# A change to a kernel

A Trainium2 kernel in raw Bass. Each change is traced through the code before it is run; then its result is given, and at the end why.

## The inputs

From the reference program:

~~~python
kernel_name = 'mk_pixart_seq_d2_seqx_r2_0ed7fa'
~~~

The reference program's inputs, by name, type and shape:

~~~text
x: float32 [8, 224, 512]
cond_1024: float32 [8, 512]
ctx_1024: float32 [8, 750, 512]
L0_xcond_ln1_w: float32 [1024, 512]
L0_xcond_ln1_b: float32 [1024]
L0_xcond_ln2_w: float32 [1024, 512]
L0_xcond_ln2_b: float32 [1024]
L0_xcond_ln3_w: float32 [1024, 512]
L0_xcond_ln3_b: float32 [1024]
L0_xcond_qkv_w: float32 [1536, 512]
L0_xcond_sa_out_w: float32 [512, 512]
L0_xcond_q_w: float32 [512, 512]
L0_xcond_k_w: float32 [512, 512]
L0_xcond_v_w: float32 [512, 512]
L0_xcond_ca_out_w: float32 [512, 512]
L0_xcond_ffn_w1: float32 [2048, 512]
L0_xcond_ffn_b1: float32 [2048]
L0_xcond_ffn_w2: float32 [512, 2048]
L0_xcond_ffn_b2: float32 [512]
L1_xcond_W_mod: float32 [512, 3072]
L1_xcond_b_mod: float32 [3072]
L1_xcond_W_qkv: float32 [512, 1536]
L1_xcond_b_qkv: float32 [1536]
L1_xcond_W_proj: float32 [512, 512]
L1_xcond_b_proj: float32 [512]
L1_xcond_W_qc: float32 [512, 512]
L1_xcond_b_qc: float32 [512]
L1_xcond_W_kvc: float32 [512, 1024]
L1_xcond_b_kvc: float32 [1024]
L1_xcond_W_cproj: float32 [512, 512]
L1_xcond_b_cproj: float32 [512]
L1_xcond_W_mlp1: float32 [512, 2048]
L1_xcond_b_mlp1: float32 [2048]
L1_xcond_W_mlp2: float32 [2048, 512]
L1_xcond_b_mlp2: float32 [512]
~~~

## The kernel

This version passes the check below. Parts that the changes do not touch are left out, as marked.

~~~python
from contextlib import ExitStack
import numpy as np
import concourse.bass as bass
from concourse import mybir
F32 = mybir.dt.float32
F32R = mybir.dt.float32r
BF16 = mybir.dt.bfloat16
ALU = mybir.AluOpType
ACT = mybir.ActivationFunctionType
AX = mybir.AxisListType
B, N, D = 8, 224, 512
NC = 750
H, HD = 16, 32
FF = 2048
P = 128
KT = D // P
TT, TP = 2, 112
HG = P // HD
NG = H // HG
SCALE = HD ** -0.5
STACK = 3 * HD
STACKM = STACK + 2
CHUNK = 1024
SWAP = [(i + HD // 2) % HD for i in range(HD)]
CREDIT = 16
class Tally:
    def __init__(self, sem):
        self.sem, self.base, self.per = sem, CREDIT, 0
    def at(self, rnd, n):
        rnd, ahead = rnd if isinstance(rnd, tuple) else (rnd, 0)
        return rnd * self.per + (self.base + ahead * self.per + n)
class Signals:
    def __init__(self, nc, ctx):
        def new(name):
            self.all[name] = Tally(ctx.enter_context(nc.semaphore(name)))
            return self.all[name]
        self.all = {}
        self.const = new("const")
        self.c_in = new("c_in")
        self.c_silu = new("c_silu")
        self.m_raw0 = new("m_raw0")
        self.m_raw1 = new("m_raw1")
        self.tr_full = new("tr_full")
        self.tr_free = new("tr_free")
        self.mod_rows = new("mod_rows")
        self.gates_out = new("gates_out")
        self.w_raw0 = new("w_raw0")
        self.w_raw1 = new("w_raw1")
        self.w_hi = new("w_hi")
        self.w_lo = new("w_lo")
        self.x_in = new("x_in")
# ... lines 52 to 61 stand in the diff
        self.ln_var = new("ln_var")
        self.rstd = new("rstd")
        self.xn_ready = new("xn_ready")
        self.cstats = new("cstats")
        self.cvar = new("cvar")
        self.crstd = new("crstd")
        self.cn_ready = new("cn_ready")
        self.ctx_full, self.ctx_free = new("ctx_full"), new("ctx_free")
        self.x_full, self.x_free = new("x_full"), new("x_free")
        self.f_full, self.f_free = new("f_full"), new("f_free")
        self.v_full, self.v_free = new("v_full"), new("v_free")
        self.y_full, self.y_free = new("y_full"), new("y_free")
        self.xm_ready = new("xm_ready")
        self.xm_hi = new("xm_hi")
        self.xm_lo = new("xm_lo")
        self.cx_hi = new("cx_hi")
        self.f_cos = new("f_cos")
        self.f_sin = new("f_sin")
        self.f_flat = new("f_flat")
        self.f_hi = new("f_hi")
        self.f_lo = new("f_lo")
        self.max_full = new("max_full")
        self.max_free = new("max_free")
        self.m_rows = new("m_rows")
        self.m_top = new("m_top")
        self.m_ready = new("m_ready")
        self.shift_full = new("shift_full")
        self.shift_free = new("shift_free")
        self.s_full = new("s_full")
# ... lines 91 to 116 left out
def f32(ap):
    return ap.bitcast(F32)
# ... lines 119 to 122 left out
def weight_chunks(w, hi, lo):
    rows, cols = w.shape
    wv = w.rearrange("(k p) n -> p k n", p=P)
    step = next(c for c in (CHUNK, 768, 512) if cols % c == 0)
    return [(wv[:, k, c:c + step], hi[:, k, c:c + step], lo[:, k, c:c + step])
            for k in range(rows // P) for c in range(0, cols, step)]
# ... lines 129 to 144 left out
def modulation(nc, s, t, io):
# ... lines 146 to 149 left out
    NV = len(chunks)
    with ExitStack() as ctx:
        def sb(name, shape, dt=F32):
            return ctx.enter_context(nc.sbuf_tensor(name, shape, dt))
        raw = sb("mod_raw", [P, 2, KT, D])
        cond = sb("cond", [P, 2, KT, B])
        rows = sb("mod_rows_sb", [B, NV, D])
        bias = sb("mod_bias", [B, NV, D])
        ps_rows = ctx.enter_context(nc.psum_tensor("ps_rows", [B, 2, D], F32))
        ps_vec = ctx.enter_context(nc.psum_tensor("ps_vec", [P, NV, KT, B], F32))
        s.plan(m_raw0=16 * NV // 2, m_raw1=16 * NV // 2, c_in=32 + 16 * 4, tr_full=NV, tr_free=NV, mod_rows=1,
             const=CONSTS, c_silu=1, gates_out=32)
        block = ctx.enter_context(nc.Block())
        @block.sync
        def _(sp):
# ... lines 165 to 177 left out
            for g, v in enumerate((8, 11)):
                sp.dma_start(io["gates"][g], rows[:, v, :]).then_inc(s.gates_out.sem, 8 * 2)
# ... lines 180 to 185 left out
        def _(pe):
# ... lines 187 to 198 left out
            for v in range(NV):
                for k in range(KT):
                    mm = pe.transpose(ps_vec[:, v, k, :], rows[:, v, k * P:(k + 1) * P], t.ident[0:B, 0:B])
            mm.then_inc(s.mod_rows.sem, 1)
        @block.vector
        def _(dve):
            dve.wait_ge(s.c_in.sem, s.c_in.at(0, 96))
            for i in range(NV):
                dve.wait_ge(s.tr_full.sem, s.tr_full.at(0, i + 1))
                dve.tensor_tensor(rows[:, i, :], ps_rows[:, i % 2, :], bias[:, i, :], ALU.add).then_inc(s.tr_free.sem, 1)
            dve.wait_ge(s.mod_rows.sem, s.mod_rows.at(0, 1))
            for ln, sc, sh in ((0, 0, 1), (1, 2, 3), (2, 4, 5), (3, 7, 6), (5, 10, 9)):
                dve.tensor_scalar(t.mod[:, ln, 0], ps_vec[:, sc], 1.0, None, ALU.add)
                dve.tensor_copy(t.mod[:, ln, 1], ps_vec[:, sh])
# ... lines 213 to 220 left out
def constants(pool, s, t):
    pool.memset(t.ident[:], 0.0).then_inc(s.const.sem, 1)
    pool.wait_ge(s.const.sem, s.const.at(0, 1))
    pool.affine_select(out=t.ident[:], in_=t.ident[:], compare_op=ALU.not_equal, fill=1.0, base=0,
# ... lines 225 to 251 left out
class Attention:
    def __init__(self, cross, layer):
        self.cross, self.layer = cross, layer
        self.keys = NC if cross else N
# ... lines 256 to 258 left out
        self.kcols = [(0, 376), (376, 750)] if cross else [(0, N)]
        self.fu = len(self.kcols) + 1
        self.mu = HG * (4 if cross else 1)
        self.gs = 1 if cross else 2
        self.fills = NG // self.gs // 2
        self.rope = layer == 0
        self.per_kind = dict(ctx=8 * cross, x=2, f=NG * self.fu, v=self.tiles, y=TT)
        body = [w for g in range(NG) for w in self.step(g)] + [(0, ("y", i)) for i in range(TT)]
        self.prologue = self.ring(self.prepare(), [None, None])
        self.rest = self.tail
        before = [(db - 1, e) for db, e in [w for w in body if w[1][0] in self.per_kind][-2:]]
        self.body = self.ring(body, before)
        self.last = self.ring([w for w in body if w[0] == 0], before)
    def nth(self, e):
        return e[1] * self.fu + e[2] if e[0] == "f" else e[1]
    def ring(self, events, before):
        used, out = list(before), []
        for db, e in events:
            if e[0] in self.per_kind:
                if e[0] not in ("f", "v") or e[-1] == 0:
                    used.append((db, e))
                out.append((db, e, len(used) % 2, used[-3]))
            else:
                out.append((db, e, None, None))
        self.tail = used[-2:]
        assert len(used) % 2 == 0
        return out
    def f(self, g, u):
        return [("f", g, u, k) for k in range(KT)]
    def v(self, *tiles):
        return [("v", i, k) for i in tiles for k in range(KT)]
    def prepare(self):
        m = [("m", 0, u) for u in range(self.mu)]
        half = self.mu // 2
        out = [("cln",)] * self.cross + [("ctx", i) for i in range(8 if self.cross else 0)]
        out += [("ln",)] + [("x", i) for i in range(2)]
        def group(g):
            fs = [self.f(g, u) for u in range(self.fu)]
            hs = [[("h", g, u)] for u in range(self.fu)]
            if self.cross:
# ... lines 299 to 305 stand in the diff
    def step(self, g):
        def mark(events, ahead=0):
            return [(ahead, e) for e in events]
        def weave(main, fill):
            out, n = [], 0
            for i, e in enumerate(main):
                out.append(e)
                while n < len(fill) * (i + 1) // len(main):
                    out.append(fill[n])
                    n += 1
            return out
        mg, md = (g + 1) % NG, (g + 1) // NG
        m = mark([("m", mg, u) for u in range(self.mu)], md)
        t0 = mark([("t", mg, 0)], md)
        t1 = mark([("t", g, 1)])
        s = [mark([("s", g, c, j) for j in range(HG)]) for c in range(self.pairs)]
        e = mark([("e", g, c) for c in range(self.pairs)])
        v = mark([("a", g, c) for c in range(self.pairs)])
        o, d = mark([("o", g)]), mark([("d", g)])
        if not self.cross:
            x = mark([("x", 0), ("x", 1)], 1)
            fh = [mark(self.f(i, 0) + self.f(i, 1), 1) for i in range(NG)]
            h = [mark([("h", i, 0), ("h", i, 1)], 1) for i in range(NG)]
            main = s[0][:2] + t1 + s[0][2:3] + m[:1] + s[0][3:] + m[1:2]
            tail = m[2:] + t0 + e + v + o + d
            if g == 0:
                return main + m[2:] + mark([("ln",)], 1) + t0 + e + v + x + weave(o + d, fh[0][:4]) + fh[0][4:] + h[0]
            if g == 1:
                return weave(main, fh[1]) + h[1] + tail
# ... lines 335 to 357 stand in the diff
    biased = layer == 1
    pre = "c" if cross else "s"
    with ExitStack() as ctx:
        def sb(name, shape, dt=F32):
            return ctx.enter_context(nc.sbuf_tensor(f"{pre}{layer}_{name}", shape, dt))
        def psum(name, shape):
            return ctx.enter_context(nc.psum_tensor(f"{pre}{layer}_ps_{name}", shape, F32))
        names = dict(k="wk", q="wq", v="wv", o="wo")
        W = {}
        if cross:
            srcs = {n: io[f"{'c' if cross else 's'}{layer}_{n}"] for n in ("wk", "wv", "wq", "wo")}
            for n in srcs:
                W[n] = (sb(n + "_hi", [P, KT, D], F32R), sb(n + "_lo", [P, KT, D], F32R))
            chunks = [c for n in ("wk", "wv", "wq", "wo") for c in weight_chunks(srcs[n], *W[n])]
        else:
            wq = (sb("qkv_hi", [P, KT, 3 * D], F32R), sb("qkv_lo", [P, KT, 3 * D], F32R))
            W["wq"], W["wk"], W["wv"] = [tuple(h[:, :, i * D:(i + 1) * D] for h in wq) for i in range(3)]
            W["wo"] = (sb("wo_hi", [P, KT, D], F32R), sb("wo_lo", [P, KT, D], F32R))
            chunks = weight_chunks(io[f"s{layer}_qkv"], *wq) + weight_chunks(io[f"s{layer}_wo"], *W["wo"])
        craw_all = sb("craw", [P, 6, D]) if cross else None
        stage = craw_all[:, 0:4].rearrange("p (s a) n -> p s (a n)", s=2) if cross else sb("stage", [P, 2, CHUNK])
        xa = sb("xa", [TP, TT, D])
        res = sb("res", [TP, TT, D])
        stt, mv, rs = sb("st", [P, 8, 6]), sb("mv", [P, 8, 2]), sb("rs", [P, 2, 8])
        xm = sb("xm", [P, 2, N])
        xh, xl = sb("xh", [P, KT, N], F32R), sb("xl", [P, KT, N], F32R)
        if cross:
# ... lines 385 to 394 stand in the diff
        kvh, kvl = (ch, cl) if cross else (xh, xl)
        wid = 376 if cross else N
        fa, fs = sb("fa", [P, 2, wid]), sb("fs", [P, 2, wid]) if a.rope else None
        if a.rope:
            cos, sin = sb("cos", [P, a.keys]), sb("sin", [P, a.keys])
        vt = sb("vt", [a.kp, a.tiles, D])
        mx, mhl = sb("mx", [TP, HG, TT]), sb("mhl", [TP, HG, TT, 2], BF16)
        mx2 = sb("mx2", [TP, HG, TT, 2]) if cross else None
        pt = sb("pt", [a.kp, 2, HG, 2, N])
        es = sb("es", [a.kp, HG, N])
        rec, af = sb("rec", [P, N]), sb("af", [P, N])
        ah, al = sb("ah", [P, NG, N], F32R), sb("al", [P, NG, N], F32R)
        if biased:
            ym = sb("ym", [TP, D])
            bq, bk = sb("bq", [P, KT]), sb("bk", [P, KT])
            bv, bo = sb("bv", [P, D]), sb("bo", [P, D])
            gate = sb("gate", [TP, D]) if not cross else None
        wk = psum("wk", [P, 2, 512])
        ps_max = psum("max", [P, 2, 512])
        ps_s = psum("s", [P, 2, 512])
        ps_o = psum("o", [P, 512])
# ... lines 416 to 426 stand in the diff
            per = 2 * a.pairs - 1
            return g * per + (2 * c - 1 if c > 0 else 0)
        def sum_pair(eng, b, g, c):
            cs = g * a.pairs + c
            eng.wait_ge(s.s_free.sem, s.s_free.at(b, (cs + 1) * HG))
            tile = [pt[:, cs % 2, :, k, :] for k in range(2)]
            if c == 0:
                eng.wait_ge(s.sum_done.sem, s.sum_done.at(b, g))
                eng.tensor_tensor(es[:], tile[0], tile[1], ALU.add).then_inc(s.e_sum.sem, 1)
            else:
                for k in range(2):
                    eng.wait_ge(s.e_sum.sem, s.e_sum.at(b, e_count(cs) + k))
                    eng.tensor_tensor(es[:], es[:], tile[k], ALU.add).then_inc(s.e_sum.sem, 1)
        def f_width(u):
            return a.kcols[u][1] - a.kcols[u][0] if u < len(a.kcols) else N
        def f_dst(g, u, half):
# ... lines 443 to 457 stand in the diff
             av_done=NG * a.pairs, sum_done=NG, stats=TT, ln_var=TT, rstd=2, xn_ready=TT,
             cstats=6 * cn, cvar=6 * cn, crstd=2 * cn, cn_ready=6 * cn,
             xm_ready=KT // 2, xm_hi=KT, xm_lo=KT, cx_hi=8 * cross,
             f_cos=nf * a.rope, f_sin=nf * a.rope, f_flat=nf * a.rope, f_hi=nf, f_lo=nf,
             m_top=2 * NG, m_ready=2 * NG, m_rows=2 * NG * cross, e_sum=NG * (2 * a.pairs - 1),
             a_rec=NG, a_flat=NG, a_hi=NG, a_lo=NG, y_mid=TT * biased, y_gate=TT * gated,
             c_in=16 * 6, const=2)
        full = dict(ctx=s.ctx_full, x=s.x_full, f=s.f_full, v=s.v_full, y=s.y_full)
        free = dict(ctx=s.ctx_free, x=s.x_free, f=s.f_free, v=s.v_free, y=s.y_free)
        block = ctx.enter_context(nc.Block())
        xv = x_src.rearrange("b (t p) d -> b p t d", p=TP)
        yv = x_dst.rearrange("b (t p) d -> b p t d", p=TP)
        @block.sync
        def _(sp):
            n = 0
            if a.rope:
                sp.dma_start(cos[:], io["cos"][:, 0:a.keys]).then_inc(s.c_in.sem, 16)
                sp.dma_start(sin[:], io["sin"][:, 0:a.keys]).then_inc(s.c_in.sem, 16)
                n += 2
            if biased:
                for dst, name in ((bq, "bq"), (bk, "bk")):
                    sp.dma_start(dst[:], io[f"{pre}_{name}"]).then_inc(s.c_in.sem, 16)
                for dst, name in ((bv, "bv"), (bo, "bo")):
                    sp.dma_start(dst[:], io[f"{pre}_{name}"].partition_broadcast(P)).then_inc(s.c_in.sem, 16)
                n += 4
            while n < 6:
                sp.dma_start(stt[:, 0, 0:2], io["cos"][:, 0:2]).then_inc(s.c_in.sem, 16)
                n += 1
                sp.wait_ge(s.c_in.sem, s.c_in.at(0, 16 * n))
            weights_sync(sp, s, chunks, stage)
            sp.wait_ge(s.w_lo.sem, s.w_lo.at(0, nchunks))
            def load(r, at):
                sp.wait_ge(s.x_full.sem, s.x_full.at(r, 0))
                sp.dma_start(xa[:], xv[at]).then_inc(s.x_in.sem, 16)
                if cross:
                    sp.wait_ge(s.ctx_full.sem, s.ctx_full.at(r, 0))
                    sp.dma_start(craw[:], io["ctx"][at].rearrange("(t p) d -> p t d", p=125)).then_inc(s.ctx_in.sem, 16)
            def refill(r, i):
                if cross:
                    done = s.s_full.at(r, (i - 1) * HG * a.pairs)
# ... lines 498 to 521 stand in the diff
                            to = slice(HD * row, HD * (row + 1))
                            sp.dma_start(f32(st2[to, i, :, j].rearrange("p a g n -> p a (g n)")),
                                         f32(src[own, i, kind].rearrange("p a g n -> p a (g n)"))).then_inc(sem, 16)
            def batch(b, more):
                if more:
                    load((b, 1), b + 1)
                if gated:
                    sp.wait_ge(s.y_gate.sem, s.y_gate.at(b, 0))
                    sp.dma_start(gate[:], io["gates"][0, b].partition_broadcast(TP)).then_inc(s.gate_in.sem, 16)
                sp.wait_ge(s.x_out.sem, s.x_out.at(b, 0))
                sp.dma_start(res[:], xv[b]).then_inc(s.res_in.sem, 16)
                if cross:
                    refill(b, 2)
                    refill(b, 3)
                if more:
                    refill((b, 1), 0)
                    refill((b, 1), 1)
                sp.wait_ge(s.y_free.sem, s.y_free.at(b, TT))
                sp.dma_start(yv[b], res[:]).then_inc(s.x_out.sem, 16)
            load(0, 0)
            refill(0, 0)
            refill(0, 1)
            with sp.Fori(0, B - 1) as b:
                batch(b, True)
            batch(B - 1, False)
            sp.wait_ge(s.x_out.sem, s.x_out.at(B, 0))
        @block.tensor
        def _(pe):
            pe.wait_ge(s.w_lo.sem, s.w_lo.at(0, nchunks))
            pe.wait_ge(s.const.sem, s.const.at(0, 2))
            def batch(b, events):
                def scores(r, g, c, j):
                    i = (g * a.pairs + c) * HG + j
                    if c == 0 and j in (0, 2):
                        pe.wait_ge(s.shift_free.sem, s.shift_free.at(r, 2 * g + j // 2 + 1))
                    pe.wait_ge(s.s_free.sem, s.s_free.at(r, i - 1))
                    for k in range(2):
                        kt = 2 * c + k
                        mm = pe.matmul(ps_s[0:a.kp, i % 2, k * N:(k + 1) * N],
                                       kstack(g, j, STACKM, kt * a.kp, (kt + 1) * a.kp),
                                       qstack(g, j, STACKM, 0, N), start=True, stop=True)
                    mm.then_inc(s.s_full.sem, 1)
                def values(r, g, c):
                    i = g * a.pairs + c
                    if c == 0:
                        pe.wait_ge(s.a_flat.sem, s.a_flat.at(r, g))
                    pe.wait_ge(s.s_free.sem, s.s_free.at(r, (i + 1) * HG))
                    for k in range(2):
                        for j in range(HG):
                            kt = 2 * c + k
                            h = g * HG + j
                            mm = pe.matmul(ps_o[HD * j:HD * (j + 1), 0:N], vt[:, kt, HD * h:HD * (h + 1)],
                                           pt[:, i % 2, j, k, :], start=(kt == 0), stop=(kt == a.tiles - 1))
                    mm.then_inc(s.av_done.sem, 1)
                def sums(r, g):
                    pe.wait_ge(s.e_sum.sem, s.e_sum.at(r, (g + 1) * (2 * a.pairs - 1)))
                    for j in range(HG):
                        mm = pe.matmul(ps_o[HD * j:HD * (j + 1), N:2 * N], t.ones[0:a.kp, 0:HD], es[:, j, :],
                                       start=True, stop=True)
                    mm.then_inc(s.sum_done.sem, 1)
                def maxima(r, g, u):
# ... lines 583 to 591 stand in the diff
                        mm = pe.matmul(ps_max[0:TP, i % 2, 0:376], qstack(g, j, STACK, q * TP, (q + 1) * TP),
                                       kstack(g, j, STACK, c0, c0 + 376), start=True, stop=True)
                    else:
                        for q in range(TT):
                            mm = pe.matmul(ps_max[0:TP, i % 2, q * N:(q + 1) * N],
                                           qstack(g, u, STACK, q * TP, (q + 1) * TP),
                                           kstack(g, u, STACK, 0, N), start=True, stop=True)
                    mm.then_inc(s.max_full.sem, 1)
                def shifts(r, g, half):
                    pe.wait_ge(s.m_ready.sem, s.m_ready.at(r, 2 * g + half + 1))
                    pe.wait_ge(s.shift_free.sem, s.shift_free.at(r, 2 * g + half))
                    for j in (2 * half, 2 * half + 1):
                        for q in range(TT):
                            c0 = (j % 2) * N + q * TP
                            mm = pe.matmul(ps_shift[STACK:STACKM, c0:c0 + TP], mhl[:, j, q, :],
                                           t.ident_bf[0:TP, 0:TP], start=True, stop=True)
                    mm.then_inc(s.shift_full.sem, 1)
                for db, e, bank, user in events:
                    kind, r = e[0], (b, db)
                    if user is not None and (kind not in ("f", "v") or e[-1] == 0):
                        db0, e0 = user
                        pe.wait_ge(free[e0[0]].sem, free[e0[0]].at((b, db0), a.nth(e0) + 1))
                    to = wk[:, bank, :] if bank is not None else None
                    if kind == "ctx":
                        k, half = e[1] // 2, e[1] % 2
                        if e[1] == 0:
                            pe.wait_ge(s.cn_ready.sem, s.cn_ready.at(r, 6)) if biased else pe.wait_ge(s.ctx_in.sem, s.ctx_in.at(r, 16))
                        for i in range(3):
                            mm = pe.transpose(to[:, i * 125:(i + 1) * 125], craw[:, 3 * half + i, k * P:(k + 1) * P],
                                              t.ident[0:125, 0:125])
                        mm.then_inc(s.ctx_full.sem, 1)
                    elif kind == "x":
                        if e[1] == 0:
                            pe.wait_ge(s.xn_ready.sem, s.xn_ready.at(r, TT))
                        for k in range(2):
                            for i in range(TT):
                                c0 = k * N + i * TP
                                kk = 2 * e[1] + k
                                mm = pe.transpose(to[:, c0:c0 + TP], xa[:, i, kk * P:(kk + 1) * P],
                                                  t.ident[0:TP, 0:TP])
                        mm.then_inc(s.x_full.sem, 1)
                    elif kind == "f":
                        _, g, u, k = e
                        isq = u == a.fu - 1
                        if k == 0 and (isq or not cross):
# ... lines 637 to 639 left out
                        wh, wl = W["wq" if isq else "wk"]
                        c0, c1 = (0, N) if isq else a.kcols[u]
                        sh, sl = (xh, xl) if isq else (kvh, kvl)
                        c = slice(g * P, (g + 1) * P)
                        mm = three_passes(pe, to[:, 0:c1 - c0], wh[:, k, c], wl[:, k, c],
                                          sh[:, k, c0:c1], sl[:, k, c0:c1], k == 0, k == KT - 1)
                        if k == KT - 1:
                            mm.then_inc(s.f_full.sem, 1)
                    elif kind == "v":
# ... lines 649 to 652 left out
                        c = slice(i * a.kp, (i + 1) * a.kp)
                        mm = three_passes(pe, to[0:a.kp, :], kvh[:, k, c], kvl[:, k, c],
                                          wh[:, k, :], wl[:, k, :], k == 0, k == KT - 1)
                        if k == KT - 1:
                            mm.then_inc(s.v_full.sem, 1)
                    elif kind == "y":
                        i = e[1]
                        pe.wait_ge(s.a_lo.sem, s.a_lo.at(r, NG))
                        wh, wl = W["wo"]
                        for k in range(KT):
                            c = slice(i * TP, (i + 1) * TP)
                            mm = three_passes(pe, to[0:TP, :], ah[:, k, c], al[:, k, c],
                                              wh[:, k, :], wl[:, k, :], k == 0, k == KT - 1)
                        mm.then_inc(s.y_full.sem, 1)
                    elif kind == "s":
                        scores(r, *e[1:])
                    elif kind == "a":
                        if e[1] == 0:
                            pe.wait_ge(s.v_free.sem, s.v_free.at(r, 2 * e[2] + 2))
                        values(r, e[1], e[2])
                    elif kind == "m":
                        maxima(r, e[1], e[2])
                    elif kind == "t":
                        shifts(r, e[1], e[2])
                    elif kind == "o":
                        sums(r, e[1])
            batch(0, a.prologue)
            for db, e in a.rest:
                pe.wait_ge(free[e[0]].sem, free[e[0]].at(0, a.nth(e) + 1))
            with pe.Fori(0, B - 1) as b:
                batch(b, a.body)
# ... lines 684 to 690 stand in the diff
            dve.wait_ge(s.c_in.sem, s.c_in.at(0, 96))
            def batch(b, events):
                for db, e, bank, user in events:
                    kind, r = e[0], (b, db)
                    if bank is not None and (kind not in ("f", "v") or e[-1] == KT - 1):
                        dve.wait_ge(full[kind].sem, full[kind].at(r, a.nth(e) + 1))
                        fr = wk[:, bank, :]
                    if kind == "cln" and biased:
                        dve.wait_ge(s.ctx_in.sem, s.ctx_in.at(r, 16))
                        ln_vector_stats(dve, s, r, craw, cst, cmv, 6, t.pad, s.cstats, s.cvar)
                        ln_vector_apply(dve, s, r, craw, cmv, crs, 6, s.crstd, s.cn_ready)
                    elif kind == "ln":
                        dve.wait_ge(s.x_in.sem, s.x_in.at(r, 16))
                        ln_vector_stats(dve, s, r, xa, stt[0:TP], mv[0:TP], TT, t.pad, s.stats, s.ln_var)
                        ln_vector_apply(dve, s, r, xa, mv[0:TP], rs[0:TP, :, 0:TT], TT, s.rstd, s.xn_ready)
                    elif kind == "ctx":
                        k, half = e[1] // 2, e[1] % 2
                        c = slice(375 * half, 375 * half + 375)
                        dve.wait_ge(s.cx_hi.sem, s.cx_hi.at(r, e[1] + 1))
                        dve.tensor_tensor(cl[:, k, c], fr[:, 0:375], f32(ch[:, k, c]), ALU.subtract).then_inc(s.ctx_free.sem, 1)
                    elif kind == "x":
                        for kk in range(2):
                            k = 2 * e[1] + kk
                            dve.wait_ge(s.xm_lo.sem, s.xm_lo.at(r, k - 1))
                            dve.tensor_scalar(xm[:, k % 2, :], fr[:, kk * N:(kk + 1) * N],
                                                   t.mod[:, ln, 0, k, bass.ds(b + db, 1)], t.mod[:, ln, 1, k, bass.ds(b + db, 1)],
                                                   ALU.mult, ALU.add).then_inc((s.xm_ready, s.x_free)[kk].sem, 1)
                    elif kind == "f" and e[-1] == KT - 1:
                        _, g, u, _ = e
                        n = a.nth(e)
                        isq = u == a.fu - 1
                        w = f_width(u)
                        c0 = 0 if isq else a.kcols[u][0]
                        dve.wait_ge(s.f_lo.sem, s.f_lo.at(r, n - 1))
                        if a.rope:
                            dve.tensor_tensor(fa[:, n % 2, 0:w], fr[:, 0:w], cos[:, c0:c0 + w], ALU.mult).then_inc(s.f_cos.sem, 1)
                            dve.stream_shuffle(fs[:, n % 2, 0:w], fr[:, 0:w], SWAP).then_inc(s.f_free.sem, 1)
                        else:
                            bias = (bq if isq else bk)[:, g:g + 1]
# ... lines 730 to 738 left out
                    elif kind == "m":
# ... lines 740 to 742 left out
                        half, nth = 2 * u // a.mu, 2 * g + 2 * u // a.mu
# ... lines 744 to 747 left out
                        else:
                            dve.tensor_reduce(mx[:, u, :], ps_max[0:TP, i % 2, 0:2 * N].rearrange("p (a n) -> p a n", a=2),
                                              AX.X, ALU.max).then_inc(s.max_free.sem, 1)
                        if last:
                            hs = slice(2 * half, 2 * half + 2)
# ... lines 753 to 762 left out
                    elif kind == "o":
# ... lines 764 to 766 left out
                        dve.reciprocal(rec[:], ps_o[:, N:2 * N]).then_inc(s.a_rec.sem, 1)
                        dve.wait_ge(s.a_rec.sem, s.a_rec.at(r, g + 1))
                        dve.tensor_tensor(af[:], ps_o[:, 0:N], rec[:], ALU.mult).then_inc(s.a_flat.sem, 1)
# ... lines 770 to 784 left out
                        dve.tensor_tensor(res[:, i, :], res[:, i, :], y, ALU.add).then_inc(s.y_free.sem, 1)
            batch(0, a.prologue)
            with dve.Fori(0, B - 1) as b:
                batch(b, a.body)
            batch(B - 1, a.last)
        @block.scalar
        def _(act):
            weights_scalar(act, s, chunks, stage)
            def batch(b, events):
                for db, e, bank, user in events:
                    kind, r = e[0], (b, db)
                    if kind == "ctx":
                        k, half = e[1] // 2, e[1] % 2
                        c = slice(375 * half, 375 * half + 375)
                        act.wait_ge(s.ctx_full.sem, s.ctx_full.at(r, e[1] + 1))
                        if e[1] == 0:
                            act.wait_ge(s.f_full.sem, s.f_full.at(r, 0))
                            act.wait_ge(s.v_full.sem, s.v_full.at(r, 0))
                        act.activation(ch[:, k, c], wk[:, bank, 0:375], ACT.Copy).then_inc(s.cx_hi.sem, 1)
                    elif kind == "x":
                        for kk in range(2):
                            k = 2 * e[1] + kk
                            if kk == 0:
                                act.wait_ge(s.xm_ready.sem, s.xm_ready.at(r, e[1] + 1))
                            else:
                                act.wait_ge(s.x_free.sem, s.x_free.at(r, e[1] + 1))
                            act.activation(xh[:, k, :], xm[:, k % 2, :], ACT.Copy).then_inc(s.xm_hi.sem, 1)
                    elif kind == "h":
# ... lines 813 to 830 stand in the diff
                    elif kind == "s":
                        _, g, c, j = e
                        cs = g * a.pairs + c
                        i = cs * HG + j
                        act.wait_ge(s.s_full.sem, s.s_full.at(r, i + 1))
                        if j == 0:
                            act.wait_ge(s.av_done.sem, s.av_done.at(r, cs - 1))
                            act.wait_ge(s.e_sum.sem, s.e_sum.at(r, e_count(cs - 1)))
                        act.activation(pt[:, cs % 2, j, :, :],
                                       ps_s[0:a.kp, i % 2, 0:2 * N].rearrange("p (a n) -> p a n", a=2),
                                       ACT.Exp, scale=SCALE).then_inc(s.s_free.sem, 1)
                    elif kind == "d":
                        g = e[1]
                        act.wait_ge(s.a_flat.sem, s.a_flat.at(r, g + 1))
                        act.activation(ah[:, g, :], af[:], ACT.Copy).then_inc(s.a_hi.sem, 1)
            batch(0, a.prologue)
            with act.Fori(0, B - 1) as b:
                batch(b, a.body)
            batch(B - 1, a.last)
        @block.gpsimd
        def _(pool):
            def batch(b, events):
                for db, e, bank, user in events:
                    kind, r = e[0], (b, db)
                    if kind == "cln" and biased:
                        ln_pool_rstd(pool, s, r, cmv, crs, t.eps[0:125, 1, 0:6], t.neghalf[0:125, 0:6], 6, s.cvar, s.crstd)
                    elif kind == "ln":
                        ln_pool_rstd(pool, s, r, mv[0:TP, 0:TT], rs[0:TP, :, 0:TT], t.eps[0:TP, layer, 0:TT],
# ... lines 859 to 864 left out
                    elif kind == "f" and a.rope and e[-1] == KT - 1:
# ... lines 866 to 868 left out
                        c0 = 0 if u == a.fu - 1 else a.kcols[u][0]
                        pool.wait_ge(s.f_free.sem, s.f_free.at(r, n + 1))
                        pool.tensor_tensor(fs[:, n % 2, 0:w], fs[:, n % 2, 0:w], sin[:, c0:c0 + w], ALU.mult).then_inc(s.f_sin.sem, 1)
# ... lines 872 to 889 left out
def feed_forward(nc, s, t, io, layer, x_src, x_dst):
    ln = 3 * layer + 2
    PB = 2
    T4 = PB * TT
    M = PB * N
# ... lines 895 to 898 left out
    with ExitStack() as ctx:
        def sb(name, shape, dt=F32):
            return ctx.enter_context(nc.sbuf_tensor(f"f{layer}_{name}", shape, dt))
# ... lines 902 to 915 left out
        ps_u = ctx.enter_context(nc.psum_tensor(f"f{layer}_u", [P, 3, 512], F32))
        ps_t = ctx.enter_context(nc.psum_tensor(f"f{layer}_t", [P, 512], F32))
        ps_y = ctx.enter_context(nc.psum_tensor(f"f{layer}_y", [P, T4, 512], F32))
        R = B // PB
        s.plan(**weights_plan(chunks), c_in=32, x_in=16, res_in=16, gate_in=16 * PB * gated, x_out=16,
# ... lines 921 to 924 left out
        block = ctx.enter_context(nc.Block())
        @block.sync
        def _(sp):
# ... lines 928 to 930 left out
            with sp.Fori(0, R) as r:
# ... lines 932 to 937 left out
                sp.wait_ge(s.x_out.sem, s.x_out.at(r, 0))
                sp.dma_start(res[:], xv[r]).then_inc(s.res_in.sem, 16)
                sp.wait_ge(s.y_ready.sem, s.y_ready.at(r, T4))
                sp.dma_start(yv[r], res[:]).then_inc(s.x_out.sem, 16)
            sp.wait_ge(s.x_out.sem, s.x_out.at(R, 0))
        @block.tensor
        def _(pe):
            pe.wait_ge(s.w_lo.sem, s.w_lo.at(0, len(chunks)))
            with pe.Fori(0, R) as r:
# ... lines 947 to 953 left out
                def up(f):
                    pe.wait_ge(s.g_flat.sem, s.g_flat.at(r, f - 2))
                    for k in range(KT):
                        c = slice(f * P, (f + 1) * P)
# ... lines 958 to 960 left out
                def down(f):
# ... lines 962 to 964 left out
                    for i in range(T4):
                        c = slice(i * TP, (i + 1) * TP)
# ... lines 967 to 978 left out
        def _(dve):
            weights_vector(dve, s, chunks, stage)
            dve.wait_ge(s.c_in.sem, s.c_in.at(0, 32))
            with dve.Fori(0, R) as r:
# ... lines 983 to 985 left out
                for k in range(KT):
                    dve.wait_ge(s.tr_full.sem, s.tr_full.at(r, k + 1))
                    dve.wait_ge(s.xm_lo.sem, s.xm_lo.at(r, k - 1))
                    for i in range(PB):
                        c = slice(i * N, (i + 1) * N)
                        dve.tensor_scalar(xm[:, k % 2, c], ps_t[:, c], t.mod[:, ln, 0, k, bass.ds(r * PB + i, 1)],
                                          t.mod[:, ln, 1, k, bass.ds(r * PB + i, 1)], ALU.mult, ALU.add).then_inc((s.xm_ready, s.tr_free)[i].sem, 1)
# ... lines 993 to 1034 left out
class Tables:
    def __init__(self, nc, ctx):
        def sb(name, shape, dt=F32):
            return ctx.enter_context(nc.sbuf_tensor(name, shape, dt))
        self.ident = sb("ident", [P, P])
        self.ident_bf = sb("ident_bf", [P, P], BF16)
        self.ones = sb("ones", [P, HD])
# ... lines 1042 to 1045 left out
def build(nc, io):
    with ExitStack() as ctx:
        s = Signals(nc, ctx)
        t = Tables(nc, ctx)
# ... lines 1050 to 1061 left out
def rope_tables():
    half = HD // 2
    inv = (np.float32(1.0) / np.float32(10000.0) ** (np.arange(half, dtype=np.float32) / np.float32(half))).astype(np.float32)
    ang = (np.arange(NC, dtype=np.float32)[:, None] * inv[None, :]).astype(np.float32)
    c, s = np.cos(ang).T.astype(np.float32), np.sin(ang).T.astype(np.float32)
    return np.tile(np.concatenate([c, c]), (HG, 1)), np.tile(np.concatenate([-s, s]), (HG, 1))
def kernel(**inputs):
# ... lines 1069 to 1074 left out
    arrays = dict(
        x=g["x"], ctx=g["ctx_1024"], condT=g["cond_1024"].T, cos=cos, sin=sin,
# ... lines 1077 to 1092 left out
    io["out"] = nc.dram_tensor("out", (B, N, D), F32, kind="ExternalOutput").ap()
    for k in ("x1", "x2", "x3"):
        io[k] = nc.dram_tensor(k, (B, N, D), F32, kind="Internal").ap()
# ... lines 1096 to 1099 left out
~~~

## The check

Each version is built for the chip and then run in the instruction-level simulator with its race detector on. The run must end, and the outputs must be finite and agree with the reference within bounds. A version can fail by a data race, a semaphore race, a deadlock, NaN or inf, wrong values, a read of memory that it has not written, or a refusal by the build. The simulator fills memory that was never written with NaN and refuses most reads of bytes that still belong to an earlier tile.

## Change 1, to the kernel above

~~~diff
--- before.py
+++ after.py
@@ -52,10 +52,8 @@
         self.res_in = new("res_in")
         self.ctx_in = new("ctx_in")
         self.gate_in = new("gate_in")
-        self.k_in0 = new("k_in0")
-        self.k_in1 = new("k_in1")
-        self.q_in0 = new("q_in0")
-        self.q_in1 = new("q_in1")
+        self.fill0 = new("fill0")
+        self.fill1 = new("fill1")
         self.x_out = new("x_out")
         self.two_waits = new("two_waits")
         self.stats = new("stats")
@@ -299,7 +297,7 @@
                 return fs[0] + fs[1] + hs[0] + hs[1] + fs[2] + hs[2]
             return fs[0] + fs[1] + hs[0] + hs[1]
         if self.cross:
-            out += group(0) + self.v(0, 1, 2) + group(1) + self.v(3, 4, 5)
+            out += group(0) + self.v(0, 1, 2) + group(1) + self.v(3, 4, 5) + self.f(2, 0) + self.f(2, 1)
         else:
             out += group(0) + group(1) + self.v(0, 1) + group(2) + group(3)
         return [(0, e) for e in out + m[:half] + [("t", 0, 0)] + m[half:]]
@@ -335,23 +333,27 @@
             if g == 2:
                 return weave(main, fh[2]) + h[2] + tail
             return weave(main, fh[3]) + h[3] + m[2:] + t0 + e + v + o + mark(self.v(0), 1) + d + mark(self.v(1), 1)
+        kg, kd = (g + 3) % NG, (g + 3) // NG
         fg, fd = (g + 2) % NG, (g + 2) // NG
-        f = [mark(self.f(fg, u), fd) for u in range(3)]
+        fk = mark(self.f(kg, 0) + self.f(kg, 1), kd)
+        fq = mark(self.f(fg, 2), fd)
         h = [mark([("h", fg, u)], fd) for u in range(3)]
         late = mark([("o", g - 1)]) if g else []
         later = mark([("d", g - 1)]) if g else []
-        scores = weave(s[0][:2] + t1 + late + s[0][2:] + later + s[1] + e[:1] + v[:1] + s[2] + e[1:2] + v[1:2], f[0] + f[1][:2])
+        scores = s[0][:2] + t1 + s[0][2:] + h[0] + late + s[1][:2] + h[1] + s[1][2:] + fq[:1] + e[:1] + v[:1] + later
+        scores += weave(s[2], fq[1:]) + h[2] + e[1:2]
+        ctx = mark([("ctx", i) for i in range(8)], 1)
+        x = mark([("ln",), ("x", 0), ("x", 1)], 1)
+        if g == 1:
+            scores += weave(m[:4], ctx)
+            return scores + v[1:2] + m[4:5] + v[2:] + m[5:8] + x + t0 + weave(m[8:14], fk) + m[14:] + e[2:]
+        scores += v[1:2] + weave(m[:3], fk[:3]) + v[2:] + weave(m[3:8], fk[3:5]) + t0
+        if g == 0:
+            return scores + mark([("cln",)], 1) + weave(m[8:14], fk[5:]) + m[14:] + e[2:]
         if g == 3:
-            maxima = weave(m[:3], f[1][2:]) + h[0] + h[1] + m[3:4] + v[2:] + weave(m[4:8], f[2]) + t0 + h[2]
             vs = mark(self.v(*range(6)), 1)
-            return scores + maxima + weave(m[8:], vs[:12]) + e[2:] + vs[12:18] + o + vs[18:20] + d + vs[20:]
-        maxima = weave(m[:3], f[1][2:]) + h[0] + h[1] + m[3:4] + v[2:] + weave(m[4:8], f[2]) + t0
-        maxima += m[8:10] + h[2]
-        if g == 0:
-            maxima += mark([("cln",)], 1)
-        if g == 1:
-            return scores + maxima + weave(m[10:], mark([("ln",)] + [("ctx", i) for i in range(8)] + [("x", 0), ("x", 1)], 1)) + e[2:]
-        return scores + maxima + m[10:] + e[2:]
+            return scores + weave(m[8:11], fk[5:]) + weave(m[11:], vs[:8]) + e[2:] + vs[8:16] + o + vs[16:20] + d + vs[20:]
+        return scores + weave(m[8:14], fk[5:]) + m[14:] + e[2:]
 def attention_phase(nc, s, t, io, cross, layer, x_src, x_dst):
     a = Attention(cross, layer)
     ln = 3 * layer + int(cross)
@@ -385,10 +387,8 @@
             craw = craw_all[0:125]
             cst, cmv, crs = sb("cst", [125, 6, 6]), sb("cmv", [125, 6, 2]), sb("crs", [125, 2, 6])
             ch, cl = sb("ch", [P, KT, NC], F32R), sb("cl", [P, KT, NC], F32R)
-            ksrc = sb("ksrc", [P, 2, NC], F32R)
-            qsrc = sb("qsrc", [P, 2, N], F32R)
-            kst = sb("kst", [P, 2, HG, NC], F32R)
-            qst = sb("qst", [P, 2, HG, N], F32R)
+            src = sb("src", [P, 2, NC + N], F32R)
+            stk = sb("stk", [P, 2, HG, NC + N], F32R)
         else:
             src = sb("src", [P, 2, 4, 2, N], F32R)
             st2 = sb("st2", [P, 2, 2, HG, 2, N], F32R)
@@ -416,11 +416,11 @@
         ps_shift = psum("shift", [P, 512])
         def kstack(g, j, rows, c0, c1):
             if cross:
-                return kst[0:rows, g % 2, j, c0:c1]
+                return stk[0:rows, g % 2, j, c0:c1]
             return st2[0:rows, g // 2, 0, j, g % 2, c0:c1]
         def qstack(g, j, rows, c0, c1):
             if cross:
-                return qst[0:rows, g % 2, j, c0:c1]
+                return stk[0:rows, g % 2, j, NC + c0:NC + c1]
             return st2[0:rows, g // 2, 1, j, g % 2, c0:c1]
         def e_count(cs):
             g, c = divmod(cs, a.pairs)
@@ -443,15 +443,15 @@
             isq = u == a.fu - 1
             if not cross:
                 return src[:, g // 2, 2 * isq + half, g % 2, :]
-            return qsrc[:, half, :] if isq else ksrc[:, half, a.kcols[u][0]:a.kcols[u][1]]
+            return src[:, half, NC:] if isq else src[:, 1 - half, a.kcols[u][0]:a.kcols[u][1]]
         slots = 2
-        dmas = 12
+        dmas = 16 if cross else 12
         nchunks = len(chunks)
         nf = NG * a.fu
         gated = biased and not cross
         cn = biased and cross
         s.plan(**weights_plan(chunks), x_in=16, res_in=16, ctx_in=16 * cross, gate_in=16 * gated,
-             k_in0=16 * dmas * a.fills, k_in1=16 * dmas * a.fills, q_in0=16 * dmas * a.fills * cross, q_in1=16 * dmas * a.fills * cross, x_out=16,
+             fill0=16 * dmas * a.fills, fill1=16 * dmas * a.fills, x_out=16,
              ctx_full=a.per_kind["ctx"], ctx_free=a.per_kind["ctx"], x_full=2, x_free=2,
              f_full=nf, f_free=nf, v_full=a.tiles, v_free=a.tiles, y_full=TT, y_free=TT, max_full=NG * a.mu, max_free=NG * a.mu,
              s_full=NG * HG * a.pairs, s_free=NG * HG * a.pairs, shift_full=NG * 2, shift_free=NG * 2,
@@ -498,24 +498,20 @@
                     sp.wait_ge(s.f_lo.sem, s.f_lo.at(r, a.nth(("f", i, 1)) + 1))
                     sp.sem_inc(s.two_waits.sem, 1)
                     sp.wait_ge(s.s_full.sem, done)
-                    sem = (s.k_in0, s.k_in1)[i % 2].sem
+                    sem = (s.fill0, s.fill1)[i % 2].sem
+                    rows = [slice(HD * j, HD * (j + 1)) for j in range(HG)]
                     for j in range(HG):
-                        own = slice(HD * j, HD * (j + 1))
-                        for row, kh in ((0, 0), (1, 0), (2, 1)):
-                            to = slice(HD * row, HD * (row + 1))
-                            sp.dma_start(f32(kst[to, i % 2, j, :]), f32(ksrc[own, kh, :])).then_inc(sem, 16)
+                        sp.dma_start(f32(stk[0:HD, i % 2, j, 0:NC]), f32(src[rows[j], 1, 0:NC])).then_inc(sem, 16)
                     sp.wait_ge(s.f_lo.sem, s.f_lo.at(r, a.nth(("f", i, 2)) + 1))
-                    sem = (s.q_in0, s.q_in1)[i % 2].sem
                     for j in range(HG):
-                        own = slice(HD * j, HD * (j + 1))
-                        for row, qh in ((0, 0), (1, 1), (2, 0)):
-                            to = slice(HD * row, HD * (row + 1))
-                            sp.dma_start(f32(qst[to, i % 2, j, :]), f32(qsrc[own, qh, :])).then_inc(sem, 16)
+                        sp.dma_start(f32(stk[HD:2 * HD, i % 2, j, :]), f32(src[rows[j], 1, :])).then_inc(sem, 16)
+                        sp.dma_start(f32(stk[2 * HD:STACK, i % 2, j, :]), f32(src[rows[j], 0, :])).then_inc(sem, 16)
+                        sp.dma_start(f32(stk[0:HD, i % 2, j, NC:]), f32(src[rows[j], 0, NC:])).then_inc(sem, 16)
                 else:
                     sp.wait_ge(s.f_lo.sem, s.f_lo.at(r, a.nth(("f", 2 * i + 1, 1)) + 1))
                     sp.sem_inc(s.two_waits.sem, 1)
                     sp.wait_ge(s.s_full.sem, s.s_full.at(r, (2 * i - 2) * HG * a.pairs))
-                    sem = (s.k_in0, s.k_in1)[i].sem
+                    sem = (s.fill0, s.fill1)[i].sem
                     for j in range(HG):
                         own = slice(HD * j, HD * (j + 1))
                         for row, kind in ((0, slice(0, 4, 2)), (1, slice(0, 4, 3)), (2, slice(1, 3, 1))):
@@ -583,9 +579,7 @@
                     i = g * a.mu + u
                     slot, fill = (g % 2, g // 2 + 1) if cross else (g // 2, 1)
                     if u == 0:
-                        pe.wait_ge((s.k_in0, s.k_in1)[slot].sem, (s.k_in0, s.k_in1)[slot].at(r, 16 * dmas * fill))
-                        if cross:
-                            pe.wait_ge((s.q_in0, s.q_in1)[slot].sem, (s.q_in0, s.q_in1)[slot].at(r, 16 * dmas * fill))
+                        pe.wait_ge((s.fill0, s.fill1)[slot].sem, (s.fill0, s.fill1)[slot].at(r, 16 * dmas * fill))
                     pe.wait_ge(s.max_free.sem, s.max_free.at(r, i - 1))
                     if cross:
                         j, q, c0 = u // 4, u // 2 % 2, (0, NC - 376)[u % 2]
@@ -684,7 +678,7 @@
             batch(B - 1, a.last)
         @block.vector
         def _(dve):
-            stack = kst[STACK:STACKM].rearrange("p a h n -> p (a h n)") if cross else \
+            stack = stk[STACK:STACKM].rearrange("p a h n -> p (a h n)") if cross else \
                 st2[STACK:STACKM, :, 0].rearrange("p a h g n -> p a (h g n)")
             dve.memset(f32(stack), -1.0).then_inc(s.const.sem, 2)
             weights_vector(dve, s, chunks, stage)
@@ -813,18 +807,18 @@
                         _, g, u = e
                         n = a.nth(("f", g, u))
                         if cross:
-                            if u != 1:
+                            if u == 0:
                                 prev = g - 1 if g else 3
-                                filled = ((s.k_in0, s.k_in1), None, (s.q_in0, s.q_in1))[u][prev % 2]
+                                filled = (s.fill0, s.fill1)[prev % 2]
                                 act.wait_ge(filled.sem, filled.at(r, 16 * dmas * (prev // 2 + 1) - (0 if g else 16 * dmas * a.fills)))
                         elif g % 2 == 0 and u == 0:
-                            act.wait_ge((s.k_in0, s.k_in1)[g // 2].sem, (s.k_in0, s.k_in1)[g // 2].at(r, 0))
+                            act.wait_ge((s.fill0, s.fill1)[g // 2].sem, (s.fill0, s.fill1)[g // 2].at(r, 0))
                         act.wait_ge(s.f_flat.sem, s.f_flat.at(r, n + 1)) if a.rope else act.wait_ge(s.f_free.sem, s.f_free.at(r, n + 1))
                         act.activation(f_dst(g, u, 0), fa[:, n % 2, 0:f_width(u)], ACT.Copy).then_inc(s.f_hi.sem, 1)
                     elif kind == "t":
                         _, g, half = e
                         act.wait_ge(s.shift_full.sem, s.shift_full.at(r, 2 * g + half + 1))
-                        q = qst[STACK:STACKM, g % 2, 2 * half:2 * half + 2, :] if cross else \
+                        q = stk[STACK:STACKM, g % 2, 2 * half:2 * half + 2, NC:] if cross else \
                             st2[STACK:STACKM, g // 2, 1, 2 * half:2 * half + 2, g % 2, :]
                         act.activation(q, ps_shift[STACK:STACKM, 0:2 * N].rearrange("p (a n) -> p a n", a=2),
                                        ACT.Copy).then_inc(s.shift_free.sem, 1)
~~~

### Trace

1. Hunks in order.
 - Semaphores `k_in0/1`, `q_in0/1` become `fill0/1`.
 - Prologue: `f(2,0)` and `f(2,1)` are appended for cross.
 - `step`: a new cross order. K projections run for group g+3, Q for g+2. `late`, `later`, `h`, `ctx`, `x` and `vs` move.
 - Buffers: `ksrc/qsrc` become `src [P,2,974]`; `kst/qst` become `stk [P,2,4,974]`.
 - `kstack/qstack`, `f_dst`, `dmas` (16 for cross) and `plan` follow.
 - `refill`: 4 + 12 DMAs. PE `maxima` has a single wait.
 - DVE memset of `stk[96:98]`. ACT `h` waits only at u == 0, and `t` writes `stk[..., NC:]`.

2. Space and layout. Old sources: 2·750·4 + 2·224·4 = 7792 B; new 2·974·4 = 7792 B. Old stacks: 24000 + 7168 = 31168 B; new 2·4·974·4 = 31168 B. Space is unchanged.

3. Does the stack hold the same values? K uses `src[:, 1 - half, ...]`, so slot 1 holds K hi and slot 0 K lo; Q hi is in slot 0 and Q lo in slot 1. Row block 0 gets `src[...,1,0:NC]` = K hi and `src[...,0,NC:]` = Q hi. Row block 1 gets all of slot 1 = K hi | Q lo. Row block 2 gets all of slot 0 = K lo | Q hi. The old tables were K (hi, hi, lo) and Q (hi, lo, hi), so the products match. Shapes are [32,750], [32,974] twice and [32,224] on both sides, with partitions in dim 0.

4. Counts. Per refill there are 4 + 4·3 = 16 DMAs, or 256 increments. `fills` is 4//1//2 = 2, so each fill semaphore takes 512 per batch, as planned. PE waits `16 * dmas * fill` = 256 or 512. For self attention `dmas` is 12 and `fills` is 1, giving 192 as before.

5. Can a DMA read `src` too early? The first four read K hi after `f_lo` of unit 1. Rows that include Q are issued after `f_lo.at(r, a.nth(("f", i, 2)) + 1)`. Both halves of `src` are complete by then.

6. Can ACT overwrite `src` while it is read? Only `if u == 0:` now waits.
 - g=1: `fill0` at 256. g=2: `fill1` at 256. g=3: `fill0` at 512.
 - g=0 of the next round: `fill1` at 512 − 512 = 0 in r = (b,1), the end of the previous batch.

 All 16 DMAs of the previous group, Q included, have landed, since only the full count says so in the Trainium skill's DMA page. Units 1 and 2 follow on the same ACT queue. The removed u == 2 wait is covered.

7. Can the merged semaphore be met by the wrong fill? Group 2's fill of `fill0` needs `s_full` at 12, so group 0's scores, which follow PE's wait for 256. It also needs h(2), behind ACT's h(1) wait on 256. No later increment can satisfy the earlier wait.

8. Stack reuse. `done = s_full.at(r, (i - 1) * HG * a.pairs)` covers group i−2, the last user of slot i%2. For i=0 of the next batch that is 48 − 12 = 36, groups 0 to 2. The Q part sits behind the same wait. Rows 96:98 are separate partitions from the DMA rows.

9. The memset now also writes the Q columns of rows 96:98. Could it land after ACT's `t`? The memset increments `const` by 2; PE waits `const` at 2 before any matmul; ACT's `t` waits `shift_full` from PE. The memset comes first. The K columns keep −1.0. ACT's output [2,2,224] matches its PSUM input.

10. Order of `f` units. Prologue: groups 0 and 1, then (2,0),(2,1). Body: step 0 does (2,2),(3,0),(3,1); step 1 (3,2),(0,0)',(0,1)'; step 2 (0,2)',(1,0)',(1,1)'; step 3 (1,2)',(2,0)',(2,1)'. The count order is contiguous, and step 3 ends where the prologue ended.

11. Does `fa` reuse deadlock? DVE waits `f_lo.at(r, n - 1)`. (2,1), n=7, needs 6 entries: h(1,2), in the prologue. (2,2), n=8, needs h(2,0), placed right after `s[0]`. (3,0), n=9, needs h(2,1); (3,1), n=10, needs h(2,2), and `h[2]` precedes `fk[:3]`. Step 3's (2,1)' needs h(1,2)', also earlier. No cycle arises here.

12. Fill waits against SP order. Step 0's h(2) needs refill 1, issued in the prologue or by SP before the previous `y_free` wait. Step 1's h(3) needs refill(b,2), which needs group 0 scores and h(2). Step 2's h(0)' needs refill(b,3): scores of groups 0 and 1, and h(3) from step 1. Step 3's h(1)' needs refill((b,1),0): scores through group 2 and h(0)'. Each condition lies in an earlier step.

13. `wk` banks. Does anything split a unit's four k entries with another ring user? `fq` is cut only by `e`, `a`, `d` and `s`; `fk` only by `a`, `m`, `t`, `cln`. `vs` starts after `fk[5:]`; in step 1 `ctx` starts after `fq`. The bank stays valid. Used lengths: prologue 2+8+2+8+6 = 26, body 2+12+6+8+2+2 = 32, last 2+4+2 = 8, all even. `rest` is now (2,0),(2,1), waiting `f_free` at 7 and 8; DVE frees both in the prologue.

14. Context overwrite in step 1. ACT waits `f_full.at(r, 0)`, twelve units of the old batch. The last, (3,2), is in `scores`, ahead of `ctx`. K units of group 3 ran in step 0, values in the prior step 3. New `fk` follows x, and PE's x1 waits for ctx7 to be freed, so `cl` is written; ACT's `ch` comes earlier. `xh` is rewritten only after PE's x transposes, which follow (3,2).

15. Moved `late`/`later`. values(g,0) waits `a_flat` g, produced by DVE's `o` in `late`, now before `s[1]`. e(g,0) waits `sum_done` g, from PE's `o`, also earlier. s(g,2) on ACT needs `av_done` 3g+1 and `e_sum` 5g+1; e0 and a0 precede `s[2]`. ACT's `d` needs only `a_flat`.

16. Is any event lost? Steps 0 and 2 use `m[:3]`, `[3:8]`, `[8:14]`, `[14:]`; step 1 uses `[:4]`, `[4:5]`, `[5:8]`, `[8:14]`, `[14:]`; step 3 `[:3]`, `[3:8]`, `[8:11]`, `[11:]`. All 16 appear once. `t0` follows m[7], the end of half 0. `vs` covers 24, after a(3,2). `cln` in step 0 needs `ctx_in`, loaded at the start of SP's batch.

17. Some lines are left out: the lo write of `f`/`h`, and DVE's `v` waits. `f_dst` takes `half`, and no printed line keeps an old name. Nothing seen fails. The riskiest access is ACT's Q hi write into `src[:, 0, NC:]` without its own wait; it is closed by `filled = (s.fill0, s.fill1)[prev % 2]` at u == 0, which counts all 16 DMAs. The forecast is a pass.

Verdict before the run: it passes the check (chance of passing: 88 in 100).

### Result

The version passed the check.

## Why change 1 passed

A near version deadlocked:

~~~text
DeadlockException: Deadlock detected!
simulate(): machine quiescent with 18 timeline(s) still parked — deadlock:
  Core 0: PE waits for ACT, ACT waits for PE.
  The program has branches, so an instruction said to be still to come may never run.
  Core 0: PE is stuck at I-3109 (Matmult, kernel.py:556): s_free (Sem156) is 152 and must be >= 153. ACT I-5841 (Activation, kernel.py:833) adds 1 on each pass of its loop, and ACT is stuck in that loop at I-5902; 223 more instructions would add to it.
  Core 0: ACT is stuck at I
~~~

From that version to this one:

~~~diff
--- before.py
+++ after.py
@@ -341,6 +341,6 @@
         late = mark([("o", g - 1)]) if g else []
         later = mark([("d", g - 1)]) if g else []
-        scores = s[0][:2] + t1 + s[0][2:] + h[0] + late + s[1][:2] + h[1] + s[1][2:] + fq[:2] + later
-        scores += weave(s[2], e[:1] + fq[2:] + v[:1]) + h[2] + e[1:2]
+        scores = s[0][:2] + t1 + s[0][2:] + h[0] + late + s[1][:2] + h[1] + s[1][2:] + fq[:1] + e[:1] + v[:1] + later
+        scores += weave(s[2], fq[1:]) + h[2] + e[1:2]
         ctx = mark([("ctx", i) for i in range(8)], 1)
         x = mark([("ln",), ("x", 0), ("x", 1)], 1)
~~~

The weakest place is the order of `a(g,0)` against `s[2]`. Two waits decide it, both in the code. PE's `scores` runs at most two tiles ahead: `pe.wait_ge(s.s_free.sem, s.s_free.at(r, i - 1))`. ACT's first exponential of each pair waits `av_done.at(r, cs - 1)` before overwriting `pt[:, cs % 2]`. For c = 2 that is 3g+1, which `a(g,0)` supplies.

PE executes its events in program order, so `a(g,0)` must come before the third tile of `s[2]`. The line `fq[:1] + e[:1] + v[:1] + later`, placed ahead of `weave(s[2], fq[1:])`, does this.

The near version wove `e[:1] + fq[2:] + v[:1]` into `s[2]`: four fills over four scores, so `v[:1]` came after the fourth. PE stopped at the third tile, which needs the first one freed; ACT held the first until `a(g,0)`, which PE had not reached.

The message fits: if the earlier self phase used 16 `s_free` per batch over 8 batches, the base is 16 + 128 = 144 (`plan` and `pairs` are not printed). Then 152 is eight freed tiles, and 153 is the ninth that i = 10 (g = 0, c = 2, j = 2) needs. ACT's stuck instruction is cut off; likely it is the `av_done` wait.

On a chip. No chip run of this version is shown, and a pass in the simulator leaves that open.

The trace in hindsight. The forecast was right. Step 15 decided it: `s(g,2)` on ACT needs `av_done` 3g+1, and "e0 and a0 precede `s[2]`". Step 17 named a different riskiest access, the Q hi write into `src`; step 6 closes that from `filled` at u == 0, but the near run shows the tighter place was `a(g,0)`. The result settles, in the simulator, the single-wait reuse of `src` and the merged fill counts of steps 4, 6 and 7. Step 17 itself notes that the lo writes and DVE's `v` waits are left out.

To carry over. When a schedule is rewoven, check for each double-buffered tile that the event freeing it on an in-order queue comes before the first event on that queue that waits, directly or through another engine, for its refill, here `a(g,0)` before the third tile of `s[2]`.
